# A change to a kernel

A Trainium2 kernel in raw Bass. Each change is traced through the code before it is run; then its result is given, and at the end why.

## The inputs

The reference program's inputs, by name, type and shape:

~~~text
L0_attn_in_features: float32 [32, 256, 128]
L0_attn_Wq: float32 [128, 128]
L0_attn_Wk: float32 [128, 128]
L0_attn_Wv: float32 [128, 128]
L0_attn_Wo: float32 [128, 128]
L0_ffn_integration_weight: float32 [128]
L0_ffn_mu: float32 [128]
L0_ffn_router_w1: float32 [128, 32]
L0_ffn_router_b1: float32 [32]
L0_ffn_router_w2: float32 [32, 8]
L0_ffn_router_b2: float32 [8]
L0_ffn_halt_w1: float32 [128, 32]
L0_ffn_halt_b1: float32 [32]
L0_ffn_halt_w2: float32 [32, 1]
L0_ffn_halt_b2: float32 [1]
L0_ffn_expert_w1: float32 [8, 256, 64]
L0_ffn_expert_b1: float32 [8, 64]
L0_ffn_expert_w2: float32 [8, 64, 384]
L0_ffn_expert_b2: float32 [8, 384]
L0_ffn_shared_w1: float32 [256, 64]
L0_ffn_shared_b1: float32 [64]
L0_ffn_shared_w2: float32 [64, 384]
L0_ffn_shared_b2: float32 [384]
L0_ffn_shared_weight: float32 []
L0_ffn_refine_w1: float32 [128, 256]
L0_ffn_refine_b1: float32 [256]
L0_ffn_refine_w2: float32 [256, 128]
L0_ffn_refine_b2: float32 [128]
L1_attn_time_maa_x: float32 [1, 1, 128]
L1_attn_time_maa_rg: float32 [1, 1, 128]
L1_attn_time_maa_wa: float32 [1, 1, 128]
L1_attn_time_maa_k: float32 [1, 1, 128]
L1_attn_time_maa_v: float32 [1, 1, 128]
L1_attn_time_maa_w1: float32 [128, 128]
L1_attn_time_maa_w2: float32 [4, 32, 128]
L1_attn_time_decay: float32 [1, 1, 128]
L1_attn_time_decay_w1: float32 [128, 64]
L1_attn_time_decay_w2: float32 [64, 128]
L1_attn_time_faaaa: float32 [1, 1, 2, 64]
L1_attn_time_aaaaa: float32 [1, 1, 128]
L1_attn_time_aaa_w1: float32 [128, 16]
L1_attn_time_aaa_w2: float32 [16, 128]
L1_attn_time_kkk_w1: float32 [128, 16]
L1_attn_time_kkk_w2: float32 [16, 128]
L1_attn_gate_w1: float32 [128, 128]
L1_attn_gate_w2: float32 [128, 128]
L1_attn_ma_w1: float32 [128, 16]
L1_attn_ma_w2: float32 [16, 128]
L1_attn_time_misc_a: float32 [1, 1, 128]
L1_attn_mk_w1: float32 [128, 16]
L1_attn_mk_w2: float32 [16, 128]
L1_attn_time_misc_k: float32 [1, 1, 128]
L1_attn_w_receptance: float32 [128, 128]
L1_attn_w_key: float32 [128, 128]
L1_attn_w_value: float32 [128, 128]
L1_attn_w_output: float32 [128, 128]
L1_attn_ln_w: float32 [128]
L1_attn_ln_b: float32 [128]
L1_ffn_conf_w: float32 [8, 128]
L1_ffn_conf_b: float32 [8]
L1_ffn_gate_w: float32 [8, 512, 128]
L1_ffn_up_w: float32 [8, 512, 128]
L1_ffn_down_w: float32 [8, 128, 512]
L1_ffn_wealth: float32 [8]
~~~

## The kernel

This version passes the check below. Parts that the changes do not touch are left out, as marked.

~~~python
from contextlib import ExitStack
from itertools import islice
import numpy as np
import concourse.bass as bass
from concourse import mybir
F32 = mybir.dt.float32
F32R = mybir.dt.float32r
BF16 = mybir.dt.bfloat16
U32 = mybir.dt.uint32
ALU = mybir.AluOpType
ACT = mybir.ActivationFunctionType
AX = mybir.AxisListType
B, T, D = 32, 256, 128
NT = B * T
# ... lines 15 to 26 left out
        self.e, self.at = e, {}
    def wait_ge(self, signal=None, *event):
        if signal is not None and not isinstance(self.e, Counting):
            n = signal.count[event]
            if n > self.at.get(signal.sem.name, 0):
                self.e.wait_ge(signal.sem, n)
                self.at[signal.sem.name] = n
class Counting:
    def then_inc(self, *a):
        return self
# ... lines 37 to 45 left out
        self.ids, self.n, self.at, self.before, self.given = list(ids), 0, {}, {}, {}
        self.held = {}
    def take(self, *use):
        i = self.ids[self.n % len(self.ids)]
        self.n += 1
        self.at[use], self.before[use] = i, self.held.get(i)
        self.held[i] = use
        return i
    def give(self, use, signal, *event):
        self.given[use] = (signal, *event)
    def free(self, *use):
        old = self.before[use]
        return self.given.get(old, ()) if old is not None else ()
# ... lines 59 to 64 left out
        self.ps = ctx.enter_context(nc.psum_tensor("ps", [128, 8, 512], F32))[:, :, :]
        self.xT = ctx.enter_context(nc.sbuf_tensor("xT", [128, NT], F32))[:, :]
        self.loaded = self.new_signal("weights", 16)
        self.ended = self.new_signal("stage_end")
    def new_signal(self, name, step=1):
        s = Signal(self.ctx.enter_context(self.nc.semaphore(f"s_{name}")), step)
        self.signals.append(s)
        return s
# ... lines 73 to 81 left out
        def sb(shape, dt=F32):
            self.n_tiles += 1
            t = stack.enter_context(self.nc.sbuf_tensor(f"t{self.n_tiles}", list(shape), dt))
            return t[tuple(slice(None) for _ in shape)]
# ... lines 86 to 88 left out
        out, at = {}, 0
# ... lines 90 to 134 left out
def stage_a(c):
    ps, xT = c.ps, c.xT
    mem = ExitStack()
    sb = c.tiles(mem)
# ... lines 139 to 141 left out
    xin = sb([128, 2, 8, 128])
# ... lines 143 to 149 left out
    xn = sb([128, 512])
    xh, xl = sb([128, 2, 512], F32R), sb([128, 2, 512], F32R)
    rl, on = sb([128, 256]), sb([128, 2, 256])
    xc, sq = sb([128, 2, 512]), sb([128, 2, 512])
    mem.close()
    x_src = c.aps["x"].rearrange("(g t p) d -> g p t d", t=8, p=128)
    x_in = [c.new_signal(f"x_in{i}", 16) for i in range(2)]
# ... lines 157 to 164 left out
    misc = c.banks([4, 5])
# ... lines 166 to 180 left out
    def pe(pe):
# ... lines 182 to 266 left out
        def pv(b, g):
# ... lines 268 to 271 left out
            for a0, a1, t in ((0, 256, 0), (256, 384, 1)):
# ... lines 273 to 276 left out
                for i in range(4):
                    p = (8 * b + 2 * g + i // 2) % SLOTS
                    m = pe.e.matmul(ps[32 * i:32 * i + 32, 6 + b % 2, 256:256 + a1 - a0], w["ones"][:, 32 * g:32 * g + 32],
                                    pt[:, p, i % 2, a0:a1], start=False, stop=(g == 3 and t == 1),
                                    skip_group_check=True)
# ... lines 282 to 294 left out
    def act(act):
# ... lines 296 to 303 left out
        def prep(u, s):
# ... lines 305 to 321 left out
            elif 3 <= s <= 10:
# ... lines 323 to 329 left out
                if n == "wk":
                    act.e.activation(tr[:, s % 2, :], ps[:, k, :], ACT.Identity,
                                     bias=w["kones"]).then_inc(*f_act(u, n, g))
# ... lines 333 to 345 left out
        def p2(b, j):
# ... lines 347 to 351 left out
            act.e.activation(pt[:, p, :, :], ps[:, k:k + 2, 0:384], ACT.Exp,
                             scale=float(8 ** -0.5)).then_inc(*prob(b, j))
# ... lines 354 to 360 left out
        dve.e.tensor_copy(identb, w["ident"])
# ... lines 362 to 386 left out
                dve.e.tensor_tensor(xn, xc[:, z, :], sq[:, z, :], ALU.mult).then_inc(*f_dve(u, "xn"))
# ... lines 388 to 459 left out
def pack_a(x):
    p = basics()
    wo = x["L0_attn_Wo"].T.reshape(4, 4, 8, 128).transpose(1, 0, 2, 3).reshape(128, 128)
    p.update(wq=by_head(x["L0_attn_Wq"].T), wk=by_head(x["L0_attn_Wk"].T), wv=x["L0_attn_Wv"].T, wo=wo,
             ones=np.tile(np.kron(np.eye(4, dtype=np.float32), np.ones((1, 8), np.float32)).reshape(1, 128), (128, 1)))
# ... lines 465 to 471 left out
def top_two(dve, done, sc, desc, r, tmp, wide=(128, 64, 8)):
    m1, m2, cand = tmp[:, :, 0:1], tmp[:, :, 1:2], tmp[:, :, 8:16]
    at, rest = tmp[:, :, 2:3], tmp[:, :, 16:24]
    wide = list(wide)
    dbc = desc.rearrange("p (a e) -> p a e", a=1).broadcast_to(wide)
    def one(i, src, mx, oh):
        dve.e.tensor_reduce(mx, src, AX.X, ALU.max).then_inc(*done(i, "max"))
        dve.wait_ge(done, i, "max")
        dve.e.tensor_tensor(cand, src, mx.broadcast_to(wide), ALU.is_equal).then_inc(*done(i, "eq"))
        dve.wait_ge(done, i, "eq")
        dve.e.tensor_tensor(cand, cand, dbc, ALU.mult).then_inc(*done(i, "rank"))
        dve.wait_ge(done, i, "rank")
        dve.e.tensor_reduce(at, cand, AX.X, ALU.max).then_inc(*done(i, "first"))
        dve.wait_ge(done, i, "first")
        dve.e.tensor_tensor(oh, cand, at.broadcast_to(wide), ALU.is_equal).then_inc(*done(i, "hot"))
        dve.wait_ge(done, i, "hot")
    one(0, sc, m1, r[:, :, 0:8])
    dve.e.tensor_scalar(rest, r[:, :, 0:8], NEG, None, ALU.mult).then_inc(*done("neg"))
    dve.wait_ge(done, "neg")
    dve.e.tensor_tensor(rest, rest, sc, ALU.add).then_inc(*done("rest"))
    dve.wait_ge(done, "rest")
    one(1, rest, m2, r[:, :, 8:16])
    dve.e.tensor_tensor(tmp[:, :, 3:4], m2, m1, ALU.subtract).then_inc(*done("diff"))
# ... lines 495 to 501 left out
class Norms:
    def __init__(self, c, name, w, xc, sq, misc, out):
# ... lines 504 to 542 stand in the diff
    for t in range(0, 16, 2):
        for it in range(2):
# ... lines 545 to 555 left out
def stage_b(c):
    ps, xT = c.ps, c.xT
    mem = ExitStack()
    sb = c.tiles(mem)
# ... lines 560 to 564 left out
    w2h = sb([128, 4])
    w1 = sb([128, 608], F32R), sb([128, 608], F32R)
# ... lines 567 to 573 stand in the diff
    hm = sb([128, 2, 4, 512])
    L, U, G = sb([128, 3, 512]), sb([128, 3, 512]), sb([128, 3, 512])
# ... lines 576 to 583 left out
    pre = c.banks([0, 1, 2, 3])
    misc = c.banks([6, 7])
    trio = c.banks([0, 3])
    norms = Norms(c, "b_ln", w, xc, sq, pre, xf)
    w_hi, w_const = c.new_signal("b_w_hi"), c.new_signal("b_w_const")
    ones = c.new_signal("b_ones")
    route, r_act, chosen = c.new_signal("b_route"), c.new_signal("b_route_act"), c.new_signal("b_chosen")
# ... lines 591 to 597 left out
        sp.wait_ge(c.ended, "A")
        sp.e.dma_start(wbuf, c.aps["wB"]).then_inc(*c.loaded("B"))
# ... lines 600 to 608 stand in the diff
            pe.wait_ge(norms.unit, t, "xn")
            pe.wait_ge(*pre.free("route", t))
            pe.e.matmul(ps[0:32, k, :], w["rw1"], xf[:, t * 512:(t + 1) * 512],
                        start=True, stop=True).then_inc(*route(t, "h"))
            pe.wait_ge(r_act, t)
            pe.wait_ge(ones, "hr")
            for j in range(4):
                m = pe.e.matmul(ps[:, 7, (4 * t + j) * 8:(4 * t + j) * 8 + 8], hr[0:33, z, j * 128:(j + 1) * 128],
                                w["rw2"], start=(t == 0 and j == 0), stop=True, skip_group_check=True)
            m.then_inc(*route(t, "logit"))
        pe.wait_ge(chosen, "weights")
        def start(t, _):
# ... lines 621 to 623 left out
            for j in range(4):
                m = pe.e.transpose(ps[0:18, k, j * 128:(j + 1) * 128], r[:, 4 * t + j, :], w["ident"])
# ... lines 626 to 632 left out
        def hidden(t, it):
            z = t % 2
            for mt in range(5):
                M = 128 if mt < 4 else 96
# ... lines 637 to 644 left out
                else:
                    pe.wait_ge(upd, t, 0, "x")
                    pe.e.matmul(ps[0:M, k, :], w["w1x"][:, cs], vx[:, z, 0, :], start=True, stop=False,
                                skip_group_check=True)
                    pe.wait_ge(upd, t, 0, "v")
                    m = pe.e.matmul(ps[0:M, k, :], w["w1v"][:, cs], vx[:, z, 1, :], start=False, stop=True,
                                    skip_group_check=True)
# ... lines 652 to 665 left out
        def three(t, it, part):
# ... lines 667 to 669 left out
            pe.wait_ge(ones, "h")
# ... lines 671 to 704 left out
    def act(act):
        act.wait_ge(c.ended, "A")
# ... lines 707 to 715 stand in the diff
            k = pre.at.get(("route", t), 0)
            act.wait_ge(route, t, "h")
            if t >= 2:
                act.wait_ge(route, t - 2, "logit")
            act.e.activation(hr[0:32, t % 2, :], ps[0:32, k, :], ACT.Gelu, bias=w["rb1"]).then_inc(*r_act(t))
            pre.give(("route", t), r_act, t)
        act.e.preload_act_table_set(NLE)
        act.wait_ge(chosen, "diff")
        act.e.activation(tmp[:, :, 4:5], tmp[:, :, 3:4], ACT.Exp).then_inc(*r_act("exp"))
        act.wait_ge(chosen, "weights")
        def start(t, _):
            if t >= 2:
                act.wait_ge(hid, t - 2, 0, 4)
            act.wait_ge(norms.unit, t, "xn")
            act.e.activation(xr[0][:, t % 2, :], xf[:, t * 512:(t + 1) * 512], ACT.Copy).then_inc(*x_hi(t))
        def hidden(t, it):
            z = t % 2
            for mt in range(5):
                M = 128 if mt < 4 else 96
# ... lines 735 to 740 left out
                act.e.activation(h[0:M, z, mt, :], ps[0:M, k, :], ACT.Gelu,
                                 bias=w["b1"][0:M, mt:mt + 1]).then_inc(*gelu(t, it, mt))
# ... lines 743 to 750 left out
            act.e.activation(th[:, z, :], ps[:, k, :], ACT.Tanh, bias=hb2h, scale=0.5).then_inc(*halt(t, it))
            misc.give(("halt", t, it), halt, t, it)
        def control(t, it):
            act.e.preload_act_table_set(NLE)
            act.wait_ge(upd, t, it, "min")
            act.e.activation(L, L, ACT.Exp).then_inc(*gate(t, it, "exp"))
            act.wait_ge(gate, t, it, "exp")
            act.e.activation(L, L, ACT.Ln, bias=w["one"]).then_inc(*gate(t, it, "ln"))
            act.e.preload_act_table_set(GELU)
            old = before_b(t, it)
            if it:
# ... lines 762 to 765 left out
                act.e.activation(U, ps[:, k:k + 3, :], ACT.Tanh, scale=0.5).then_inc(*gate(t, it, "a"))
# ... lines 767 to 771 left out
            act.e.activation(G, ps[:, k:k + 3, :], ACT.Tanh, scale=0.5).then_inc(*gate(t, it, "g"))
            trio.give(("three", t, it, 2), gate, t, it, "g")
        def refine(t, _):
            for mt in range(2):
# ... lines 776 to 778 left out
                act.e.activation(h[:, t % 2, mt, :], ps[:, k, :], ACT.Gelu,
                                 bias=w["rfb1"][:, mt:mt + 1]).then_inc(*fine_a(t, mt))
# ... lines 781 to 784 left out
    def dve(dve):
# ... lines 786 to 788 left out
        dve.e.tensor_tensor(w1[1], w["w1x"], w1[0].bitcast(F32), ALU.subtract).then_inc(*w_const("w1"))
        for s, (hi, lo) in enumerate(b2):
            own = w["rows"][:, s:s + 1]
            dve.e.tensor_scalar(hi, w["b2"], own, None, ALU.mult).then_inc(*w_const("b2hi", s))
# ... lines 793 to 803 stand in the diff
        dve.e.tensor_scalar(w2h[:, 0:1], w["hb2"], 0.5, None, ALU.mult).then_inc(*w_const("hb"))
# ... lines 805 to 811 left out
        dve.e.tensor_copy(sc, ps[:, 7, :].rearrange("p (t k) -> p t k", k=8)).then_inc(*chosen("sc"))
        dve.wait_ge(chosen, "sc")
        top_two(dve, chosen, sc, w["desc"], r, tmp)
        two_weights(dve, chosen, r_act, r, tmp)
# ... lines 816 to 962 left out
    p.update(rw1=f("router_w1"), rb1=col(f("router_b1")),
             rw2=np.concatenate([f("router_w2"), f("router_b2")[None]], 0),
             desc=np.tile(np.arange(8, 0, -1, dtype=np.float32), (128, 1)))
# ... lines 966 to 1007 left out
    at = [0]
# ... lines 1009 to 1046 left out
def stage_c(c):
    ps, xT = c.ps, c.xT
    mem = ExitStack()
    sb = c.tiles(mem)
    w, wbuf = c.weights("C", sb)
    xc, sq = sb([128, 2, 512]), sb([128, 2, 512])
# ... lines 1053 to 1073 left out
    pairs, misc = c.banks([0, 2]), c.banks([4, 5, 6, 7])
# ... lines 1075 to 1101 left out
    def pe(pe):
# ... lines 1103 to 1149 left out
        def chunk(k, s):
# ... lines 1151 to 1153 left out
            if s <= 2:
# ... lines 1155 to 1157 left out
                for n in range(2):
# ... lines 1159 to 1161 left out
                    for j in range(2):
                        lhs = LB[:, li, j, cols] if li < 4 else (bR2[:, z, cols] if j == 0 else kB[:, z, cols])
                        m = pe.e.matmul(ps[:, b + n, j * 256:j * 256 + 256], lhs, rhs, start=(j == 0), stop=(j == 1),
                                        skip_group_check=True)
# ... lines 1166 to 1172 left out
            elif s == 4:
# ... lines 1174 to 1176 left out
                for h in range(2):
                    pe.e.matmul(ps[:, b, h * 128:h * 128 + 128], mtv[:, h, 0, :], w["ident"], start=(h == 0), stop=True,
                                skip_group_check=True)
# ... lines 1180 to 1183 left out
            elif s <= 9:
# ... lines 1185 to 1197 left out
                if n < 4:
                    b = misc.take("sq", k, n)
                    pe.wait_ge(*misc.free("sq", k, n))
                    for h in range(2):
                        m = pe.e.matmul(ps[:, b, h * 256:h * 256 + 128], xx[h], xt[h], start=(h == 0), stop=True,
                                        skip_group_check=True)
# ... lines 1204 to 1480 left out
                dve.e.tensor_tensor(xc[:, z, :], xT[:, u * 512:u * 512 + 512], bank("mean"),
                                    ALU.subtract).then_inc(*e_dve(u, "xc"))
# ... lines 1483 to 1487 left out
                dve.e.tensor_tensor(P[0], xc[:, z, :], sq[:, z, :], ALU.mult).then_inc(*e_dve(u, "xn"))
# ... lines 1489 to 1520 left out
                dve.e.tensor_scalar(P[1], P[1], -1.0, -0.5, ALU.mult, ALU.add).then_inc(*e_dve(u, "sp"))
# ... lines 1522 to 1651 left out
                    dve.e.tensor_copy(cur, N[:, z, 0, :, :]).then_inc(*s_dve(u, "S", 0))
# ... lines 1653 to 1666 left out
                    dve.e.tensor_tensor(nxt, nxt, by(ps[:, k, 0:128], 64), ALU.add).then_inc(*s_dve(u, "S", ck))
# ... lines 1668 to 1749 left out
def pack_c(x):
# ... lines 1751 to 1753 left out
    blk = np.kron(np.eye(2, dtype=np.float32), np.ones((64, 64), np.float32))
    p["one"] = np.ones((128, 1), np.float32)
# ... lines 1756 to 1770 left out
    p.update(wr=f("w_receptance").T, wk=f("w_key").T, wv=f("w_value").T, wo=f("w_output").T,
             gw1=f("gate_w1"), gw2=f("gate_w2"), lnw=col(f("ln_w")), lnb=col(f("ln_b")),
             gneps=np.full((128, 1), 0.00064, np.float32), k10ln2=np.full((128, 1), 10 * np.log(2), np.float32))
# ... lines 1774 to 1777 left out
    p["kw2"] = np.concatenate([f("time_kkk_w2"), z(16, 128), f("mk_w2")], 0)
    return stack(p, LAYOUT["C"])
# ... lines 1780 to 1786 stand in the diff
    raw, out = sb([128, 2, 1536]), sb([128, 2, 3072], F32R)
    empty = sb([128, ROW])
# ... lines 1789 to 1794 left out
    c.xS = c.nc.dram_tensor("sorted", (ROWS_D, ROW), F32, kind="Internal").ap()
    c.yS = c.nc.dram_tensor("answers", (2 * NT, D), F32, kind="Internal").ap()
    dst = c.wS.rearrange("(e p) n -> e p n", p=128)
    rows = c.xS.rearrange("(n p k) c -> n p k c", n=4, p=128)
    def sp(sp):
        sp.wait_ge(blank, "row")
        for n in range(4):
            sp.e.dma_start(rows[n], empty.rearrange("p (k c) -> p k c", k=1)
                           .broadcast_to([128, ROWS_D // 512, ROW])).then_inc(*c.emptied(n))
# ... lines 1804 to 1812 left out
    def pool(pool):
        pool.e.memset(empty, 0.0).then_inc(*blank("zero"))
        pool.wait_ge(blank, "zero")
        pool.e.memset(empty[:, 128:129].bitcast(U32), NOWHERE).then_inc(*blank("row"))
        for e in range(8):
# ... lines 1818 to 1823 left out
            pool.e.tensor_tensor(out[:, z, 1536:3072], raw[:, z, :], out[:, z, 0:1536].bitcast(F32),
                                 ALU.subtract).then_inc(*lo(e))
# ... lines 1826 to 1831 left out
def steps_d():
    later = []
    yield "tile", 0, 0
    for i in range(TILES):
        for h in range(4):
            yield "unit", i, h
# ... lines 1838 to 1840 left out
            if h == 1 and i + 1 < TILES:
# ... lines 1842 to 1846 left out
    yield "back", TILES - 1, 0
def stage_d(c):
    ps, xT = c.ps, c.xT
    mem = ExitStack()
    sb = c.tiles(mem)
    w, wbuf = c.weights("D", sb)
    table = sb([128, 2, TILES], mybir.dt.int32)
# ... lines 1854 to 1860 stand in the diff
    slot, part = sb1([128, 8, 16]), sb1([128, 16, 8])
    dest = sb1([128, 2, 64])
    index = sb1([128, 2, 64], U32)
    tb = sb1([128, 6, TILES])
    te = sb1([128, 4, 8])
# ... lines 1866 to 1872 stand in the diff
    yT, yr = sb([128, 2, 512]), sb([128, 2, 4, 128])
    mem.close()
    pre, turn = c.banks([2, 3, 4, 5]), c.banks([6, 7])
    gb, ub, acc, misc = c.banks([2, 3]), c.banks([4, 5]), c.banks([0, 1]), c.banks([6, 7])
    norms = Norms(c, "d_ln", w, xc1, sq, pre, xn)
    route, r_act = c.new_signal("d_route"), c.new_signal("d_route_act")
    chosen = [c.new_signal(f"d_chosen{i}") for i in range(4)]
    turned, row1, row2 = c.new_signal("d_turned"), c.new_signal("d_row1"), c.new_signal("d_row2")
# ... lines 1881 to 1887 stand in the diff
    h_hi, h_lo_dve, h_lo_pool = c.new_signal("d_h_hi"), c.new_signal("d_h_lo_dve"), c.new_signal("d_h_lo_pool")
    downed, y_act, y_pe, y_dve = (c.new_signal(f"d_y_{n}") for n in ("down", "act", "pe", "dve"))
    y_out = [c.new_signal(f"d_y_out{i}", 16) for i in range(2)]
    c.answered = y_out
# ... lines 1892 to 1895 left out
    def sp(sp):
# ... lines 1897 to 1899 left out
        for bt in range(2, 4):
            sp.wait_ge(scattered[bt % 2], bt)
# ... lines 1902 to 1911 stand in the diff
    def pe(pe):
        pe.wait_ge(c.ended, "C")
        pe.wait_ge(c.loaded, "D")
        def router(t):
            pe.wait_ge(norms.unit, t, "xn")
            for j in range(4 * t, 4 * t + 4):
                pe.e.matmul(ps[:, 0, j * 8:j * 8 + 8], xn[:, t % 3, (j % 4) * 128:(j % 4) * 128 + 128], w["cw"],
                            start=(j == 0), stop=False, skip_group_check=True)
                m = pe.e.matmul(ps[:, 0, j * 8:j * 8 + 8], w["ones"][0:1, :], w["cbias"],
                                start=False, stop=True, skip_group_check=True)
            m.then_inc(*route(t))
            k = turn.take(t)
            pe.wait_ge(*turn.free(t))
            if t >= 2:
                pe.wait_ge(row1, t - 2)
            for j in range(4):
                m = pe.e.transpose(ps[:, k, j * 128:j * 128 + 128], xn[:, t % 3, j * 128:j * 128 + 128], w["ident"])
            m.then_inc(*turned(t))
        def ranks(bt):
            out = ps[:, 1, bt * 128:bt * 128 + 128]
            pe.wait_ge(ranked, bt, "prior")
            pe.e.matmul(out, w["before"], many.rearrange("p e j -> p (e j)"), start=(bt == 0), stop=False,
# ... lines 1934 to 1947 stand in the diff
        pe.wait_ge(*pre.free("total"))
        pe.e.matmul(ps[:, k, 0:8], w["ones"], run, start=True, stop=True).then_inc(*rank("total"))
# ... lines 1950 to 1959 stand in the diff
            parts = lambda n: [wts[:, z, lo + 512 * n + 128 * h:lo + 512 * n + 128 * h + 128] for lo in (0, 1536)]
            kg = gb.take("g", i, h)
            pe.wait_ge(x_lo, i)
            pe.wait_ge(w_in[z], i)
            pe.wait_ge(*gb.free("g", i, h))
            mm3(pe, ps[:, kg, :], parts(0), [a[:, z, :] for a in xr]).then_inc(*gate(i, h))
            ku = ub.take("u", i, h)
            pe.wait_ge(*ub.free("u", i, h))
            mm3(pe, ps[:, ku, :], parts(1), [a[:, z, :] for a in xr]).then_inc(*up(i, h))
# ... lines 1969 to 1978 left out
        def back(i, _):
# ... lines 1980 to 1982 left out
            for s in range(4):
                m = pe.e.transpose(ps[:, k, s * 128:s * 128 + 128], yT[:, i % 2, s * 128:s * 128 + 128], w["ident"])
            m.then_inc(*y_pe(i))
        do = dict(tile=tile, unit=unit, down=down, back=back)
        for step, i, h in steps_d():
            do[step](i, h)
    def act(act):
# ... lines 1990 to 1992 left out
        def row(t):
            bt, j, k = t // 4, t % 4 * 4, turn.at.get((t,), 0)
            act.wait_ge(turned, t)
            if bt >= 2:
                act.wait_ge(scattered[bt % 2], bt - 2)
            act.e.activation(rows[0][:, bt % 2, j:j + 4, 0:128], ps[:, k, :].rearrange("p (j n) -> p j n", n=128),
                             ACT.Copy).then_inc(*row1(t))
        def route_exp(bt):
            act.wait_ge(route, 4 * bt + 3)
            act.e.activation(sc[:, 16 * bt:16 * bt + 16, :],
                             ps[:, 0, bt * 128:bt * 128 + 128].rearrange("p (t k) -> p t k", k=8), ACT.Exp,
                             scale=-1.0).then_inc(*r_act("sc", bt))
        def weight_exp(bt):
# ... lines 2006 to 2022 stand in the diff
        def tile(i, _):
# ... lines 2024 to 2028 left out
        def unit(i, h):
            n, kg = 4 * i + h, gb.at.get(("g", i, h), 0)
            act.wait_ge(gate, i, h)
            if n >= 4:
                h_low(act, *unit_at(n - 4))
            act.e.activation(sg[:, n % 4, :], ps[:, kg, :], ACT.Silu).then_inc(*silu(i, h))
            gb.give(("g", i, h), silu, i, h)
            act.wait_ge(prod, i, h)
            if n >= 3:
                act.wait_ge(downed, *unit_at(n - 3))
            act.e.activation(hhr[0][:, n % 3, :], sg[:, n % 4, :], ACT.Copy).then_inc(*h_hi(i, h))
# ... lines 2040 to 2047 left out
        do = dict(tile=tile, unit=unit, down=down)
# ... lines 2049 to 2051 left out
    def dve(dve):
# ... lines 2053 to 2055 left out
        def row(t):
            bt, j, k = t // 4, t % 4 * 4, turn.at.get((t,), 0)
            dve.wait_ge(row1, t)
            dve.e.tensor_copy(rows[1][:, bt % 2, j:j + 4, 0:128],
                              ps[:, k, :].rearrange("p (j n) -> p j n", n=128)).then_inc(*row2(t))
            turn.give((t,), row2, t)
        def choose(bt):
            bs, done = slice(16 * bt, 16 * bt + 16), chosen[bt]
            sb, rb = sc[:, bs, :], r[:, bs, :]
            dve.wait_ge(r_act, "sc", bt)
            dve.e.tensor_scalar(sb, sb, 1.0, None, ALU.add).then_inc(*done("sc1"))
            dve.wait_ge(done, "sc1")
            dve.e.reciprocal(sb, sb).then_inc(*done("sc2"))
            dve.wait_ge(done, "sc2")
            dve.e.tensor_tensor(sb, sb, w["wealth"].rearrange("p (a e) -> p a e", a=1).broadcast_to(wide),
                                ALU.mult).then_inc(*done("sc"))
            dve.wait_ge(done, "sc")
            top_two(dve, done, sb, w["desc"], rb, tmp[:, bs, :], wide)
            dve.e.tensor_tensor(many, rb[:, :, 0:8].rearrange("p j e -> p e j"),
                                rb[:, :, 8:16].rearrange("p j e -> p e j"), ALU.add).then_inc(*ranked(bt, "many"))
            flat = lambda v: v.rearrange("p e j -> p (e j)")
            before = prior[:, bt % 2, :, :]
            dve.wait_ge(ranked, bt, "many")
            dve.e.tensor_tensor_scan(flat(upto), w["reset"], flat(many), 0.0, ALU.mult,
                                     ALU.add).then_inc(*ranked(bt, "upto"))
            dve.wait_ge(ranked, bt, "upto")
            if bt >= 2:
                dve.wait_ge(rank, bt - 2)
            m = dve.e.tensor_tensor(flat(before), flat(upto), flat(many), ALU.subtract)
            if bt:
                m.then_inc(*ranked(bt, "own"))
                dve.wait_ge(ranked, bt, "own")
                m = dve.e.tensor_tensor(before, before, run.rearrange("p (e j) -> p e j", j=1)
                                        .broadcast_to([128, 8, 16]), ALU.add)
            m.then_inc(*ranked(bt, "prior"))
            if bt:
                dve.wait_ge(ranked, bt, "prior")
                dve.e.tensor_tensor(run, run, upto[:, :, 15], ALU.add).then_inc(*ranked(bt, "run"))
            else:
                dve.e.tensor_copy(run, upto[:, :, 15]).then_inc(*ranked(bt, "run"))
        def place(bt):
            bs, done = slice(16 * bt, 16 * bt + 16), chosen[bt]
            rb = r[:, bs, :]
            two_weights(dve, done, r_act, rb, tmp[:, bs, :], ("exp", bt))
            dve.wait_ge(rank, bt)
            dve.e.tensor_tensor(slot, ps[:, 1, bt * 128:bt * 128 + 128].rearrange("p (e j) -> p e j", j=16),
                                w["base"].rearrange("p (e j) -> p e j", j=16), ALU.add).then_inc(*ranked(bt, "slot"))
            dve.wait_ge(ranked, bt, "slot")
            dve.wait_ge(done, "weights")
            if bt >= 2:
                dve.wait_ge(scattered[bt % 2], bt - 2)
            for k in range(2):
                dve.e.tensor_tensor(part, rb[:, :, 8 * k:8 * k + 8], slot.rearrange("p e j -> p j e"),
                                    ALU.mult).then_inc(*ranked(bt, "part", k))
                dve.wait_ge(ranked, bt, "part", k)
                dve.e.tensor_reduce(dest[:, k, bs], part, AX.X, ALU.add).then_inc(*ranked(bt, "dest", k))
                dve.wait_ge(ranked, bt, "dest", k)
                dve.e.tensor_copy(index[:, k, bs], dest[:, k, bs])
                dve.e.tensor_copy(rows[k][:, bt % 2, :, 128].bitcast(U32),
# ... lines 2115 to 2131 stand in the diff
        need, last = te[:, 0, :], te[:, 1, :]
        owner, start, spare = tb[:, 0, :], tb[:, 1, :], tb[:, 2, :]
        tiles = lambda v: v.rearrange("p (a e) -> p a e", a=1).broadcast_to([128, TILES, 8])
        dve.wait_ge(rank, "total")
        dve.e.tensor_scalar(need, ps[:, k, 0:8], 255.5, 1.0 / SLOTS_D, ALU.add, ALU.mult).then_inc(*tabled("n1"))
# ... lines 2137 to 2141 left out
        dve.e.tensor_tensor_scan(last, w["ones"][:, 0:8], need, 0.0, ALU.mult, ALU.add).then_inc(*tabled("last"))
        dve.wait_ge(tabled, "last")
        dve.e.tensor_tensor(cmp[:, 0, :, :], w["count"].rearrange("p (i a) -> p i a", a=1)
                            .broadcast_to([128, TILES, 8]), tiles(last), ALU.is_ge).then_inc(*tabled("past"))
# ... lines 2146 to 2151 left out
        dve.e.scalar_tensor_tensor(out=start, in0=start, scalar=-float(SLOTS_D), in1=w["count512"], op0=ALU.mult,
                                   op1=ALU.add).then_inc(*tabled("within"))
        dve.wait_ge(tabled, "within")
        dve.e.scalar_tensor_tensor(out=start, in0=owner, scalar=float(AREA), in1=start, op0=ALU.mult,
                                   op1=ALU.add).then_inc(*tabled("row"))
# ... lines 2157 to 2161 left out
        for bt in range(2, 4):
            dve.wait_ge(scattered[bt % 2], bt)
        def tile(i, _):
# ... lines 2165 to 2168 left out
            dve.e.tensor_tensor(xr[1][:, i % 2, :], ps[:, k, :], xr[0][:, i % 2, :].bitcast(F32),
                                ALU.subtract).then_inc(*x_lo(i))
            misc.give(("x", i), x_lo, i)
        def unit(i, h):
            n, ku = 4 * i + h, ub.at.get(("u", i, h), 0)
            sgn = sg[:, n % 4, :]
            dve.wait_ge(up, i, h)
            dve.wait_ge(silu, i, h)
            dve.e.tensor_tensor(sgn, sgn, ps[:, ku, :], ALU.mult).then_inc(*prod(i, h))
            ub.give(("u", i, h), prod, i, h)
            if h != 1:
                dve.wait_ge(h_hi, i, h)
                if n >= 3:
                    dve.wait_ge(downed, *unit_at(n - 3))
                dve.e.tensor_tensor(hhr[1][:, n % 3, :], sgn, hhr[0][:, n % 3, :].bitcast(F32),
                                    ALU.subtract).then_inc(*h_lo_dve(i, h))
        def back(i, _):
            k = misc.at.get(("y", i), 0)
            dve.wait_ge(y_pe, i)
# ... lines 2188 to 2194 stand in the diff
            if step in do:
                do[step](i, h)
        dve.wait_ge(y_out[(TILES - 2) % 2], TILES - 2)
        dve.wait_ge(y_out[(TILES - 1) % 2], TILES - 1)
        dve.e.tensor_copy(table[:, 0, :], table[:, 0, :]).then_inc(*c.ended("D"))
    def pool(pool):
        pool.wait_ge(c.ended, "C")
        def scatter(bt):
            pool.wait_ge(ranked, bt, "index")
# ... lines 2204 to 2206 left out
            for j in range(16):
                for k in range(2):
                    to = bass.IndirectOffsetOnAxis(index[:, k, 16 * bt + j:16 * bt + j + 1], 0)
                    sig = scattered[bt % 2](bt, j, k) if (j, k) != (15, 1) else scattered[bt % 2](bt)
                    pool.e.indirect_dma_start(c.xS, to, rows[k][:, bt % 2, j, :], None).then_inc(*sig)
        for bt in range(4):
            scatter(bt)
        pool.wait_ge(tabled, "table")
        for bt in range(2, 4):
            pool.wait_ge(scattered[bt % 2], bt)
        def unit(i, h):
            n = 4 * i + h
            if h == 1:
                pool.wait_ge(h_hi, i, h)
                if n >= 3:
                    pool.wait_ge(downed, *unit_at(n - 3))
                pool.e.tensor_tensor(hhr[1][:, n % 3, :], sg[:, n % 4, :], hhr[0][:, n % 3, :].bitcast(F32),
                                     ALU.subtract).then_inc(*h_lo_pool(i, h))
# ... lines 2225 to 2231 stand in the diff
        do = dict(unit=unit, back=back)
        for step, i, h in steps_d():
# ... lines 2234 to 2236 left out
def pack_d(x):
# ... lines 2238 to 2241 left out
    place = np.arange(2)[None, :, None] * NT + np.arange(64)[None, None, :] * 128 + i[:, None, None]
    p.update(cw=f("conf_w").T, cbias=f("conf_b")[None], ones=np.ones((128, 128), np.float32),
             wealth=rows(f("wealth")), desc=rows(np.arange(8, 0, -1)),
             before=(i[:, None] < i[None, :]).astype(np.float32), reset=rows(i % 16 != 0), base=rows(i // 16 * AREA),
             count=rows(np.arange(TILES)), count512=rows(np.arange(TILES) * SLOTS_D),
             place=place.reshape(128, 128).astype(np.uint32).view(np.float32))
# ... lines 2248 to 2253 left out
LAYOUT["O"] = [("ident", 128, 128)]
def write_out(c):
    ps, xT = c.ps, c.xT
    mem = ExitStack()
    sb = c.tiles(mem)
# ... lines 2259 to 2263 left out
    misc = c.banks([2, 3, 4, 5, 6, 7])
    turned, first, second = c.new_signal("o_turned"), c.new_signal("o_first"), c.new_signal("o_second")
    sent = [c.new_signal(f"o_sent{i}", 16) for i in range(2)]
    y_in = [c.new_signal(f"o_y_in{i}", 16) for i in range(3)]
    def pe(pe):
        pe.wait_ge(c.ended, "D")
        pe.wait_ge(c.loaded, "O")
        for g in range(8):
            for h in range(2):
                k = misc.take(g, h)
                pe.wait_ge(*misc.free(g, h))
                for j in range(4):
                    c0 = (g * 8 + h * 4 + j) * 128
                    m = pe.e.transpose(ps[:, k, j * 128:(j + 1) * 128], xT[:, c0:c0 + 128], w["ident"])
                m.then_inc(*turned(g, h))
    def act(act):
        act.wait_ge(c.ended, "D")
    def dve(dve):
        dve.wait_ge(c.ended, "D")
        for g in range(8):
            dve.wait_ge(y_in[g % 3], g)
            if g >= 2:
                dve.wait_ge(sent[g % 2], g - 2)
            for h in range(2):
                k, to = misc.at.get((g, h), 0), ob[:, g % 2, 4 * h:4 * h + 4, :]
                dve.wait_ge(turned, g, h)
                dve.e.tensor_tensor(to, ps[:, k, :].rearrange("p (t d) -> p t d", t=4),
                                    ya[:, g % 3, 0, 4 * h:4 * h + 4, :], ALU.add).then_inc(*first(g, h))
                misc.give((g, h), first, g, h)
            for h in range(2):
                to = ob[:, g % 2, 4 * h:4 * h + 4, :]
                dve.wait_ge(first, g, h)
                dve.e.tensor_tensor(to, to, ya[:, g % 3, 1, 4 * h:4 * h + 4, :], ALU.add).then_inc(*second(g, h))
# ... lines 2297 to 2395 left out
~~~

## The check

Each version is built for the chip and then run in the instruction-level simulator with its race detector on. The run must end, and the outputs must be finite and agree with the reference within bounds. A version can fail by a data race, a semaphore race, a deadlock, NaN or inf, wrong values, a read of memory that it has not written, or a refusal by the build. The simulator fills memory that was never written with NaN and refuses most reads of bytes that still belong to an earlier tile.

## Change 1, to the kernel above

~~~diff
--- before.py
+++ after.py
@@ -504,39 +504,46 @@
         self.c, self.w, self.xc, self.sq, self.misc, self.out = c, w, xc, sq, misc, out
         self.whole = len(out.shape) == 2
         self.stat, self.root, self.unit = (c.new_signal(f"{name}_{n}") for n in ("stat", "root", "unit"))
-    def pe1(self, pe, t):
-        k = self.misc.take("ln1", t)
-        pe.wait_ge(*self.misc.free("ln1", t))
-        pe.e.matmul(self.c.ps[:, k, :], self.w["mean"], self.c.xT[:, t * 512:t * 512 + 512],
-                    start=True, stop=True).then_inc(*self.stat(t, "mean"))
-    def pe2(self, pe, t):
-        k = self.misc.take("ln2", t)
-        pe.wait_ge(self.root, t, "sq")
-        pe.wait_ge(*self.misc.free("ln2", t))
-        pe.e.matmul(self.c.ps[:, k, :], self.w["mean"], self.sq[:, t % 2, :],
-                    start=True, stop=True).then_inc(*self.stat(t, "var"))
-    def act1(self, act, t):
-        act.wait_ge(self.unit, t, "xc")
-        act.e.activation(self.sq[:, t % 2, :], self.xc[:, t % 2, :], ACT.Square).then_inc(*self.root(t, "sq"))
-    def act2(self, act, t):
-        k, sq = self.misc.at.get(("ln2", t), 0), self.sq[:, t % 2, :]
-        act.wait_ge(self.stat, t, "var")
-        act.e.activation(sq, self.c.ps[:, k, :], ACT.Ln, bias=self.w["eps"]).then_inc(*self.root(t, "ln"))
-        self.misc.give(("ln2", t), self.root, t, "ln")
-        act.wait_ge(self.root, t, "ln")
-        act.e.activation(sq, sq, ACT.Exp, scale=-0.5).then_inc(*self.root(t, "rs"))
-    def dve1(self, dve, t):
-        k = self.misc.at.get(("ln1", t), 0)
-        dve.wait_ge(self.stat, t, "mean")
-        if t >= 2:
-            dve.wait_ge(self.unit, t - 2, "xn")
-        dve.e.tensor_tensor(self.xc[:, t % 2, :], self.c.xT[:, t * 512:t * 512 + 512], self.c.ps[:, k, :],
-                            ALU.subtract).then_inc(*self.unit(t, "xc"))
-        self.misc.give(("ln1", t), self.unit, t, "xc")
-    def dve2(self, dve, t):
-        dve.wait_ge(self.root, t, "rs")
-        out = self.out[:, t * 512:t * 512 + 512] if self.whole else self.out[:, t % 3, :]
-        dve.e.tensor_tensor(out, self.xc[:, t % 2, :], self.sq[:, t % 2, :], ALU.mult).then_inc(*self.unit(t, "xn"))
+    def pe(self, pe, n):
+        if n < 16:
+            k = self.misc.take("ln1", n)
+            pe.wait_ge(*self.misc.free("ln1", n))
+            pe.e.matmul(self.c.ps[:, k, :], self.w["mean"], self.c.xT[:, n * 512:n * 512 + 512],
+                        start=True, stop=True).then_inc(*self.stat(n, "mean"))
+        if 0 <= n - 1 < 16:
+            t = n - 1
+            k = self.misc.take("ln2", t)
+            pe.wait_ge(self.root, t, "sq")
+            pe.wait_ge(*self.misc.free("ln2", t))
+            pe.e.matmul(self.c.ps[:, k, :], self.w["mean"], self.sq[:, t % 3, :],
+                        start=True, stop=True).then_inc(*self.stat(t, "var"))
+    def act(self, act, n):
+        if n < 16:
+            act.wait_ge(self.unit, n, "xc")
+            act.e.activation(self.sq[:, n % 3, :], self.xc[:, n % 3, :], ACT.Square).then_inc(*self.root(n, "sq"))
+        if 0 <= n - 1 < 16:
+            t = n - 1
+            k, sq = self.misc.at.get(("ln2", t), 0), self.sq[:, t % 3, :]
+            act.wait_ge(self.stat, t, "var")
+            act.e.activation(sq, self.c.ps[:, k, :], ACT.Ln, bias=self.w["eps"]).then_inc(*self.root(t, "ln"))
+            self.misc.give(("ln2", t), self.root, t, "ln")
+            act.wait_ge(self.root, t, "ln")
+            act.e.activation(sq, sq, ACT.Exp, scale=-0.5).then_inc(*self.root(t, "rs"))
+    def dve(self, dve, n):
+        if 0 <= n - 2 < 16:
+            t = n - 2
+            out = self.out[:, t * 512:t * 512 + 512] if self.whole else self.out[:, t % 3, :]
+            dve.wait_ge(self.root, t, "rs")
+            dve.e.tensor_tensor(out, self.xc[:, t % 3, :], self.sq[:, t % 3, :],
+                                ALU.mult).then_inc(*self.unit(t, "xn"))
+        if n < 16:
+            k = self.misc.at.get(("ln1", n), 0)
+            dve.wait_ge(self.stat, n, "mean")
+            if n >= 3:
+                dve.wait_ge(self.unit, n - 3, "xn")
+            dve.e.tensor_tensor(self.xc[:, n % 3, :], self.c.xT[:, n * 512:n * 512 + 512], self.c.ps[:, k, :],
+                                ALU.subtract).then_inc(*self.unit(n, "xc"))
+            self.misc.give(("ln1", n), self.unit, n, "xc")
 def steps_b():
     yield "start", 0, 0
     yield "start", 1, 0
@@ -567,7 +574,7 @@
     b2 = [(sb([16, 384], F32R), sb([16, 384], F32R)) for _ in range(2)]
     early = ExitStack()
     sb1 = c.tiles(early)
-    xc, sq = sb1([128, 2, 512]), sb1([128, 2, 512])
+    xc, sq = sb1([128, 3, 512]), sb1([128, 3, 512])
     sc, tmp = sb1([128, 64, 8]), sb1([128, 64, 24])
     early.close()
     h = sb([128, 2, 5, 512])
@@ -600,9 +607,8 @@
     def pe(pe):
         pe.wait_ge(c.ended, "A")
         pe.wait_ge(c.loaded, "B")
-        for t in range(16):
-            norms.pe1(pe, t)
-            norms.pe2(pe, t)
+        for n in range(17):
+            norms.pe(pe, n)
         for t in range(16):
             z = t % 2
             k = pre.take("route", t)
@@ -707,9 +713,8 @@
         act.wait_ge(c.loaded, "B")
         act.e.activation(w1[0], w["w1x"], ACT.Copy).then_inc(*w_hi("w1"))
         act.e.preload_act_table_set(NLE)
-        for t in range(16):
-            norms.act1(act, t)
-            norms.act2(act, t)
+        for n in range(17):
+            norms.act(act, n)
         act.e.activation(w2h[:, 1:2], w["sw"], ACT.Exp, scale=-1.0).then_inc(*w_hi("sw"))
         act.e.preload_act_table_set(GELU)
         for t in range(16):
@@ -793,11 +798,8 @@
             dve.wait_ge(w_const, "b2hi", s)
             dve.e.scalar_tensor_tensor(out=lo, in0=w["b2"], scalar=own, in1=hi.bitcast(F32), op0=ALU.mult,
                                        op1=ALU.subtract).then_inc(*w_const(*(("b2",) if s else ("b2lo",))))
-        for t in range(16):
-            norms.dve1(dve, t)
-            if t:
-                norms.dve2(dve, t - 1)
-        norms.dve2(dve, 15)
+        for n in range(18):
+            norms.dve(dve, n)
         dve.e.tensor_copy(selb.rearrange("p (i n) -> p i n", n=64),
                           w["ident"][0:16, 0:16].rearrange("p (i n) -> p i n", n=1)
                           .broadcast_to([16, 16, 64])).then_inc(*w_const("sel"))
@@ -1780,7 +1782,7 @@
 LAYOUT["D"] = [("mean", 128, 128), ("ident", 128, 128), ("eps", 128, 1), ("cw", 128, 8), ("cbias", 1, 8), ("ones", 128, 128),
                ("wealth", 128, 8), ("desc", 128, 8), ("before", 128, 128), ("reset", 128, 128), ("base", 128, 128),
                ("count", 128, 39), ("count512", 128, 39), ("place", 128, 128)]
-ROW, AREA, SLOTS_D, TILES = 130, 8192, 512, 39
+ROW, AREA, SLOTS_D, TILES, DEEP = 130, 8192, 512, 39, 6
 ROWS_D = 8 * AREA + TILES * SLOTS_D
 NOWHERE = 0x7F000000
 def prepare(c, sb):
@@ -1854,7 +1856,7 @@
     early = ExitStack()
     sb1 = c.tiles(early)
     r, sc, tmp = sb1([128, 64, 18]), sb1([128, 64, 8]), sb1([128, 64, 24])
-    xc1, sq, xn = sb1([128, 2, 512]), sb1([128, 2, 512]), sb1([128, 3, 512])
+    xc1, sq, xn = sb1([128, 3, 512]), sb1([128, 3, 512]), sb1([128, 3, 512])
     rows = [sb1([128, 2, 16, ROW]) for _ in range(2)]
     many, upto, prior = sb1([128, 8, 16]), sb1([128, 8, 16]), sb1([128, 2, 8, 16])
     run = sb1([128, 8])
@@ -1866,7 +1868,7 @@
     cmp = sb1([128, 2, TILES, 8])
     early.close()
     wts = sb([128, 2, 3072], F32R)
-    xin = sb([128, 3, 4, ROW])
+    xin = sb([128, DEEP, 4, ROW])
     xr = sb([128, 2, 512], F32R), sb([128, 2, 512], F32R)
     sg = sb([128, 4, 512])
     hhr = sb([128, 3, 512], F32R), sb([128, 3, 512], F32R)
@@ -1881,7 +1883,7 @@
     rank, ranked = c.new_signal("d_rank"), c.new_signal("d_ranked")
     scattered = [c.new_signal(f"d_scattered{i}", 16) for i in range(2)]
     tabled = c.new_signal("d_tabled")
-    x_in = [c.new_signal(f"d_x_in{i}", 16) for i in range(3)]
+    x_in = [c.new_signal(f"d_x_in{i}", 16) for i in range(DEEP)]
     w_in = [c.new_signal(f"d_w_in{i}", 16) for i in range(2)]
     x_pe, x_hi, x_lo = c.new_signal("d_x_pe"), c.new_signal("d_x_hi"), c.new_signal("d_x_lo")
     gate, up, silu, prod = (c.new_signal(f"d_{n}") for n in ("gate", "up", "silu", "prod"))
@@ -1902,10 +1904,10 @@
         for i in range(TILES):
             first = sp.e.value_load(table[0:1, 0, i:i + 1], min_val=0, max_val=ROWS_D - SLOTS_D)
             own = sp.e.value_load(table[0:1, 1, i:i + 1], min_val=0, max_val=896)
-            if i >= 3:
-                sp.wait_ge(y_out[(i - 3) % 2], i - 3)
-            sp.e.dma_start(xin[:, i % 3, :, :], c.xS[bass.ds(first, SLOTS_D), :].rearrange("(s p) n -> p s n", p=128)
-                           ).then_inc(*x_in[i % 3](i))
+            if i >= DEEP:
+                sp.wait_ge(y_out[(i - DEEP) % 2], i - DEEP)
+            sp.e.dma_start(xin[:, i % DEEP, :, :], c.xS[bass.ds(first, SLOTS_D), :].rearrange("(s p) n -> p s n", p=128)
+                           ).then_inc(*x_in[i % DEEP](i))
             if i >= 2:
                 sp.wait_ge(downed, i - 2, 3)
             sp.e.dma_start(wts[:, i % 2, :].bitcast(F32), c.wS[bass.ds(own, 128), :]).then_inc(*w_in[i % 2](i))
@@ -1934,14 +1936,12 @@
                         skip_group_check=True)
             pe.e.matmul(out, w["ones"], prior[:, bt % 2, :, :].rearrange("p e j -> p (e j)"), start=False, stop=True,
                         skip_group_check=True).then_inc(*rank(bt))
-        for t in range(16):
-            norms.pe1(pe, t)
-            if t:
-                router(t - 1)
-            norms.pe2(pe, t)
-            if t % 4 == 2 and t > 4:
-                ranks(t // 4 - 1)
-        router(15)
+        for n in range(19):
+            norms.pe(pe, n)
+            if n >= 3:
+                router(n - 3)
+            if n > 7 and n % 4 == 0:
+                ranks(n // 4 - 2)
         ranks(3)
         pe.wait_ge(ranked, 3, "run")
         k = pre.take("total")
@@ -1950,10 +1950,10 @@
         pe.wait_ge(tabled, "table")
         def tile(i, _):
             k = misc.take("x", i)
-            pe.wait_ge(x_in[i % 3], i)
+            pe.wait_ge(x_in[i % DEEP], i)
             pe.wait_ge(*misc.free("x", i))
             for s in range(4):
-                m = pe.e.transpose(ps[:, k, s * 128:s * 128 + 128], xin[:, i % 3, s, 0:128], w["ident"])
+                m = pe.e.transpose(ps[:, k, s * 128:s * 128 + 128], xin[:, i % DEEP, s, 0:128], w["ident"])
             m.then_inc(*x_pe(i))
         def unit(i, h):
             z, cs = i % 2, slice(128 * h, 128 * h + 128)
@@ -2006,17 +2006,14 @@
             bs = slice(16 * bt, 16 * bt + 16)
             act.wait_ge(chosen[bt], "diff")
             act.e.activation(tmp[:, bs, 4:5], tmp[:, bs, 3:4], ACT.Exp).then_inc(*r_act("exp", bt))
-        for t in range(16):
-            norms.act1(act, t)
-            if t:
-                row(t - 1)
-            if t % 4 == 0 and t:
-                route_exp(t // 4 - 1)
-            norms.act2(act, t)
-            if t % 4 == 1 and t > 1:
-                weight_exp(t // 4 - 1)
-        row(15)
-        route_exp(3)
+        for n in range(19):
+            norms.act(act, n)
+            if n >= 3:
+                row(n - 3)
+            if n >= 6 and n % 4 == 2:
+                route_exp(n // 4 - 1)
+            if n >= 7 and n % 4 == 3:
+                weight_exp(n // 4 - 1)
         weight_exp(3)
         act.e.preload_act_table_set(SILU)
         act.wait_ge(tabled, "table")
@@ -2115,17 +2112,14 @@
                                   w["place"][:, k * 64 + 16 * bt:k * 64 + 16 * bt + 16].bitcast(U32))
                 m = dve.e.tensor_copy(rows[k][:, bt % 2, :, 129], rb[:, :, 16 + k])
             m.then_inc(*ranked(bt, "index"))
-        for t in range(16):
-            norms.dve1(dve, t)
-            if t:
-                norms.dve2(dve, t - 1)
-                row(t - 1)
-            if t % 4 == 1 and t > 1:
-                choose(t // 4 - 1)
-            if t % 4 == 2 and t > 2:
-                place(t // 4 - 1)
-        norms.dve2(dve, 15)
-        row(15)
+        for n in range(19):
+            norms.dve(dve, n)
+            if n >= 3:
+                row(n - 3)
+            if n >= 7 and n % 4 == 3:
+                choose(n // 4 - 1)
+            if n >= 8 and n % 4 == 0:
+                place(n // 4 - 2)
         choose(3)
         place(3)
         k = pre.at.get(("total",), 0)
@@ -2188,7 +2182,7 @@
             if i >= 2:
                 dve.wait_ge(y_out[i % 2], i - 2)
             dve.e.tensor_tensor(yr[:, i % 2, :, :], ps[:, k, :].rearrange("p (s n) -> p s n", n=128),
-                                xin[:, i % 3, :, 129:130].broadcast_to([128, 4, 128]), ALU.mult).then_inc(*y_dve(i))
+                                xin[:, i % DEEP, :, 129:130].broadcast_to([128, 4, 128]), ALU.mult).then_inc(*y_dve(i))
             misc.give(("y", i), y_dve, i)
         do = dict(tile=tile, unit=unit, back=back)
         for step, i, h in steps_d():
@@ -2225,7 +2219,7 @@
         def back(i, _):
             pool.wait_ge(y_dve, i)
             for s in range(4):
-                to = bass.IndirectOffsetOnAxis(xin[:, i % 3, s, 128:129].bitcast(U32), 0)
+                to = bass.IndirectOffsetOnAxis(xin[:, i % DEEP, s, 128:129].bitcast(U32), 0)
                 sig = y_out[i % 2](i, s) if s < 3 else y_out[i % 2](i)
                 pool.e.indirect_dma_start(c.yS, to, yr[:, i % 2, s, :], None, bounds_check=2 * NT - 1,
                                           oob_is_err=False).then_inc(*sig)
~~~

### Trace

**1. The diff, hunk by hunk.**
- `Norms`: `pe1/pe2/act1/act2/dve1/dve2` become `pe/act/dve(n)`. Mean is at n, variance and root at n-1, xn at n-2. `xc` and `sq` are indexed `% 3`.
- Stage B: `xc, sq` become `[128, 3, 512]`. PE and ACT loop 17 times, DVE 18.
- Constants: `DEEP = 6`.
- Stage D buffers: `xc1, sq` get 3 slots, `xin` gets DEEP slots, and there are DEEP `x_in` semaphores.
- Stage D sp: the reuse wait becomes `y_out(i - DEEP)`.
- Stage D PE: 19 trips, `router(n - 3)`, and `ranks` at n=8,12,16. `tile` uses `% DEEP`.
- Stage D ACT: `row(n-3)`, `route_exp` at n=6,10,14,18, and `weight_exp` at n=7,11,15.
- Stage D DVE: `row(n-3)`, `choose` at 7,11,15, and `place` at 8,12,16.
- Stage D `back` on DVE and pool: `xin[:, i % DEEP]`.

**2. Bank rotation in `Norms`.** Four banks are taken in PE order. ln1(0) is take 0, ln1(n) is take 2n-1, and ln2(t) is take 2t+2 (t=15 is take 31). So ln1(n) follows ln1(n-2) in its bank and waits for `unit(n-2,"xc")`. ln2(t) follows ln2(t-2) and waits for `root(t-2,"ln")`; ln2(1) follows ln1(0) in the first bank. Each previous reader is the one that gave the bank back, so the rotation is sound.

**3. Can the new order block?** First trips of stage B:
- PE n=0 writes mean 0, and DVE n=0 writes xc0.
- PE n=1 writes mean 1, then waits for sq0, which ACT n=0 supplies.
- ACT n=1 needs xc1 (DVE n=1) and var0.
- DVE n=2 waits for rs0 from ACT n=1, then writes xc2, which ACT n=2 needs.

A middle trip, n=8: DVE needs rs6 from ACT n=7, which needs var6 from PE n=7, which needs sq6 from ACT n=6. At the last, n=16 handles var15 and rs15, and DVE n=17 writes xn15. No cycle forms.

**4. Slots modulo 3.** DVE writes xc(n) after `self.unit, n - 3, "xn"`. xn(n-3) itself waited for rs(n-3), so Square and the variance matmul are past that slot. ACT writes `sq[:, n % 3]` after `unit(n,"xc")`, which DVE issues only after waiting for xn(n-3). Each of `unit`, `root` and `stat` is incremented by one engine, in the same order as its counts.

**5. Stage B memory.** The early block is now 6144+6144+2048+6144 = 20480 bytes. `h` is 2·5·512·4 = 20480 bytes, so the peak does not rise. `tmp` now reaches bytes 18432 to 20480, the part under `h[:, 1, 4, :]`. ACT's gelu writes to `h` come after `act.wait_ge(chosen, "weights")`. Whatever sets the ones row behind `ones, "h"` is in left-out lines. Slot z=0, mt=4 lay over `sc` in the passing version, but which event that write waits for cannot be read here.

**6. Stage D memory.** `xin` grows to 6·4·130·4 = 12480 bytes. The late block is about 24576+12480+8192+8192+12288+4096+4096 = 73920 bytes and the early one about 72 KB. With `xT` at 32768 bytes and roughly 4 KB of weights, this is far below the roughly 208 KiB usable. Do slots 3 to 5, loaded without a `y_out` wait, land on live `rows`? sp runs `sp.wait_ge(scattered[bt % 2], bt)` for bt 2 and 3, ahead of the loop, so the scatters have read `rows`. The table wait itself is in left-out lines.

**7. `xin` reuse.** Tile 6 uses slot 0 after `y_out[0]` for tile 0. That follows the PE transposes, the DVE multiply by column 129 and the pool's offset reads. Tiles of equal parity cannot mix in `y_out`, because DVE `back(i)` waits for `y_out(i-2)` before it writes `yr`. Each x_in slot has its own semaphore, as the Trainium skill's DMA page asks. All `% 3` uses of `xin` in the printed lines have changed.

**8. The `xn` ring in stage D.** DVE at n writes `xn[:, (n-2) % 3]`, which held t=n-5. Its PE readers are the router matmuls and transposes. DVE ran `row(n-5)` at trip n-2 and waited for `row1(n-5)`, which follows `turned(n-5)`. For n=8, xn(6) overwrites xn(3) after row(3) at n=6. That reuse is covered.

**9. Router, row and choose progress.** PE n=7 runs `router(4)`, needing xn4 (DVE n=6), and `turn.free` needs row2(2) (DVE n=5). ACT n=7 runs `weight_exp(0)` after xc7, var6 and turned(4). DVE n=7 runs `choose(0)` after `r_act("sc",0)` from ACT n=6. `place(0)` at DVE n=8 needs rank(0) from PE n=8, whose inputs are ready. `many` is rewritten in `choose(1)` at n=11, after `place(0)` waited for rank(0). The last batch runs after the loop in the same order, and no deadlock appears.

**10. Bank 1.** `ranks(1)` writes `ps[:, 1, 128:256]` after `ranked(1,"prior")`. DVE makes that in `choose(1)` at n=11, after `place(0)` (n=8) read bank 1 and its result was awaited. This one stays ordered.

**11. Bank 0.** `router(t)` writes `ps[:, 0, ...]`, and `route_exp(bt)` on ACT reads `ps[:, 0, bt * 128:...]`. What keeps `router(4)` (columns 128 to 160) off the bank while ACT reads columns 0 to 128 for bt=0?

Before the change, ACT at t=4 ran `act1(4)`, `row(3)`, `route_exp(0)`, `act2(4)`. PE's `router(4)` waited for `unit(4,"xn")`, which needs rs4 from `act2(4)`, issued behind `route_exp(0)`. That was the closing chain.

**12. The same chain after the change.** ACT n=5 makes rs4. ACT n=6 runs Square 6, Ln/Exp 5, row(3), `route_exp(0)`. PE n=7 waits for:
- ln1(7): `unit(5,"xc")`, from DVE n=5.
- ln2(6): `root(6,"sq")`, the first ACT instruction of n=6, and `root(4,"ln")`.
- router(4): `unit(4,"xn")`, from DVE n=6, which needs only rs4.

The `turn` wait (row2(2)) and `row1(2)` come after the router matmuls and point to earlier trips anyway. None of these counts includes `r_act("sc",0)` or any ACT event behind it. The matmuls and `route_exp(0)` are therefore unordered. `router(8)` against `route_exp(1)` and `router(12)` against `route_exp(2)` have the same gap.

**13. Does disjointness of columns help?** The PSUM page of the Trainium skill says a TensorE write and a ScalarE read of one bank and quadrant collide even on disjoint columns, and asks for semaphores by bank. Both accesses span all partitions of bank 0. Two 512-column matmuls stand between `router(3)` and `router(4)`, so actual overlap in time may be rare, but nothing enforces it.

**14. Weighing.** Stage B, the DEEP ring, slot reuse and progress hold on the printed lines. The fault left is the PSUM bank conflict between `route_exp(0)` and `router(4)` in stage D, lost when rs4 moved ahead of `route_exp(0)`. If the detector judges by ordering and bank, it should report this first. If it only compares bytes or actual times, the version would probably pass. The forecast is a data race on bank 0.

Verdict before the run: it fails with a data race (chance of passing: 36 in 100).

### Result

The version failed with a data race.

~~~text
PsumBankConflict: PSUM bank conflict (core 0): Activation READ(ps) and the earlier PE WRITE(ps) both use PSUM bank 0, partitions 0-31, and nothing orders them: the earlier instruction is PE instruction #13943 and engine Activation is only synchronized with PE instructions through #13933.
Prior Instruction I-17319 :  PE Matmult out=[dt.float32@ps_set+152:[[4096, 128], [1, 8]]] in=[dt.float32@t101_set+265:[[1007, 1], [1, 8]], dt.float32@t101_set+273:[[1007, 1], [1, 128]]] start_tensor_calc=False stop_tensor_calc=True tile_size=(32, 128) tile_position=(0, 0)  update:S[s_d_route]++1
Current Instruction I-25027 : ACT Activation wait:S[s_d_route]>=4 out=[dt.float32@t104_set:[[512, 128], [1, 128]]] in=[dt.float32@ps_set:[[4096, 128], [1, 128]], 0, -1, 0] func=ActivationFunctionType.Exp  update:S[s_d_route_act]++1
~~~

## Trying a fix

Step 12 found this. PE #13943, writing column 152 with `route` as its update, is the last matmul of `router(4)`; the `ps` read waiting for `s_d_route` >= 4 is `route_exp(0)`. A wait at each batch's first router cures all three pairs and keeps the new order.

~~~diff
--- before.py
+++ after.py
@@ -1917,4 +1917,6 @@
         def router(t):
             pe.wait_ge(norms.unit, t, "xn")
+            if t and t % 4 == 0:
+                pe.wait_ge(r_act, "sc", t // 4 - 1)
             for j in range(4 * t, 4 * t + 4):
                 pe.e.matmul(ps[:, 0, j * 8:j * 8 + 8], xn[:, t % 3, (j % 4) * 128:(j % 4) * 128 + 128], w["cw"],
~~~

`router(4)`, `router(8)` and `router(12)` now wait for the completed reads of bank 0. PE at n=7 waits for ACT at n=6, which needs only `route(3)` and norm work PE has issued by n=6, so no cycle forms; n=11 and n=15 repeat this. `r_act` has one incrementing engine, and no space is added. Banks 1, 6 and 7 look ordered. The remaining risk is a fault in the tile loop with `DEEP` slots, which the first failure may hide. Chance of passing: 88 in 100.

The patched version passed the check.

The run confirms the ordering the wait adds and shows no hidden second fault; the patched version was not run on a chip. "needs only `route(3)` and norm work" is too narrow: ACT at n=6 also needs xc6 from DVE and `turned(3)` for `row(3)`, both available. The patch cures the fault. It gives up overlap of `router(4)`, and the PE work behind it, with `route_exp(0)`; no run tested the three batches separately.

## Why change 1 failed

The rule comes from the message (one bank, nothing orders the accesses) and from the PSUM page of the Trainium skill: a TensorE write and a ScalarE read of one bank and quadrant collide even at disjoint columns, giving error 1004 and wrong read data. Before the change, `act2(4)` stood behind `route_exp(0)` on ACT's queue. A chip would be harmed if the two overlapped in time, which nothing in the failing version prevents.

The trace in hindsight. The forecast was right. Step 12 decided it, with step 11 naming the lost protection. The ids fit too: after #13933, which matches the last transpose of `router(3)` that `row(3)` waited for, come two norm matmuls and eight router matmuls, ending at #13943.

Step 2 is false in two cases. "ln1(n) follows ln1(n-2)" fails at n=2: take 3 is the first use of its bank, so ln1(2) has no bank wait and needs none. "ln2(t) follows ln2(t-2)" fails at t=15: take 31 follows take 27, which is ln1(14), so the wait is on `unit(14,"xc")`. That is harmless too, since the wait is still for the bank's last reader.

Steps 5 and 6 rested partly on left-out lines. The first result settles step 14's doubt: for two engines on one PSUM bank and quadrant, the detector judges by bank and ordering, not by bytes. The patched version's pass agrees, since it kept bank 0 and the columns and added only the wait.

To carry over. When a software pipeline is made deeper, list each PSUM bank that one engine writes in pieces while another reads earlier pieces, and check whether the old order came only from a value issued behind the read on the reader's queue, since moving that value earlier removes it.
